# Non-local attention block with group normalization, batch normalization and residual

A Trainium2 kernel in raw Bass, and a series of changes to it. Each change is traced through the code, then its result is given.

Each of four images is worked as 256 tiles of a symmetric 4096 by 4096 product matrix, in 8 row blocks of 32 steps. Tensor makes products in the two halves of `fps`, and vector's `take_f` copies them into slots of `ring` while it gathers row and column maxima. Right tiles are exponentiated in `ring` and transposed by tensor; chunks above the diagonal are also spilled to DRAM and come back as left tiles, from which gpsimd subtracts `maxrow` before scalar exponentiates them. Every tile is then split into a high and a low part and multiplied into `yps`. Engines are ordered against each other by counted semaphores; `sps` is one PSUM area shared by several small tensor jobs, and `shared_free` makes tensor wait for the reader of the use listed just before.

## The inputs

The reference program's inputs, by name, type and shape:

~~~text
x: float32 [4, 256, 64, 64]
L0_conv_g_w: float32 [128, 256]
L0_conv_g_b: float32 [128]
L0_conv_W_w: float32 [256, 128]
L0_conv_W_b: float32 [256]
L0_conv_gamma: float32 [256]
L0_conv_beta: float32 [256]
~~~

## The kernel

This version passes the check below. Parts that the changes do not touch are left out, as marked.

~~~python
from contextlib import ExitStack
import concourse.bass as bass
from concourse import mybir
F32 = mybir.dt.float32
F32R = mybir.dt.float32r
ALU = mybir.AluOpType
ACT = mybir.ActivationFunctionType
AX = mybir.AxisListType
P = 128
B, C, N = 4, 256, 4096
CI = 128
K = C // P
W = 512
NB = N // W
T = W // P
TPB = NB * T
TILES = NB * TPB
X_CUTS = 2
GROUP = 8
GN_EPS, BN_EPS = 1e-5, 1e-5
SLOTS = 8
LBUFS = 5
HIS, LOS = 3, 2
LAG = 2
HEAD = 12
def pair(i, j):
    return i * NB - i * (i + 1) // 2 + (j - i - 1)
PAIRS = NB * (NB - 1) // 2
CHUNKS = [(j, c) for j in range(NB) for c in range(j, NB)]
CHUNK_NO = {jc: u for u, jc in enumerate(CHUNKS)}
SLOT = [0, 1, 2, 3, 4, 5, 6, 7,
        0, 1, 2, 3, 4, 5, 6,
        7, 0, 1, 2, 3, 4,
        5, 6, 7, 0, 1,
        2, 3, 4, 5,
        6, 7, 1,
        3, 2,
        3]
BEFORE = {u: max((v for v in range(u) if SLOT[v] == SLOT[u]), default=None) for u in range(len(CHUNKS))}
PRODUCTS = [(j, c, t) for j, c in CHUNKS for t in range(T)]
PRODUCT_NO = {jct: s for s, jct in enumerate(PRODUCTS)}
NPROD = len(PRODUCTS)
NLEFT = PAIRS * T
def plan_tiles(j):
    nr, nl = T * (NB - j), T * j
    end = 1 if j < NB - 1 else 0.12
    right = [(end * q / (nr - 1), j + q // T, q % T) for q in range(nr)]
    left = [(0.05 + 0.85 * (q + 0.5) / nl, q // T, q % T) for q in range(nl)]
    return [(c, r) for _, c, r in sorted(right + left)]
ORDER = [plan_tiles(j) for j in range(NB)]
def tile(p):
    j, i = divmod(p, TPB)
    c, r = ORDER[j][i]
    return j, c, r, c < j
LEFT = [p for p in range(TILES) if tile(p)[3]]
RIGHT = [p for p in range(TILES) if not tile(p)[3]]
LEFT_NO = {p: w for w, p in enumerate(LEFT)}
RIGHT_NO = {p: n for n, p in enumerate(RIGHT)}
LEFT_OF = {j: [w for w, p in enumerate(LEFT) if p // TPB == j] for j in range(1, NB)}
PE_SUMS = (NB - 2, NB - 1)
ADDED = [w for w, p in enumerate(LEFT) if p // TPB not in PE_SUMS]
NADD = len(ADDED)
HI_BUF = [p % HIS for p in range(TILES - 1)] + [1]
HI_BEFORE = [max(q for q in range(p - 2 * HIS, p) if HI_BUF[q % TILES] == HI_BUF[p]) for p in range(TILES)]
ADDS_AT = [[w for w in ADDED if min(LEFT[w] + 1, (LEFT[w] // TPB + 1) * TPB - 1) == p] for p in range(TILES)]
IN_PSUM = [p for p in range(TILES) if not tile(p)[3] or p // TPB in PE_SUMS]
PSUM_NO = {p: n for n, p in enumerate(IN_PSUM)}
def last_use(u):
    j, c = CHUNKS[u]
    return j * TPB + ORDER[j].index((c, T - 1))
def plan_products():
    at = {}
    for j in range(1, NB):
        n = T * (NB - j)
        steps = range((j - 1) * TPB, (j - 1) * TPB + 25)
        where = [s for s in steps if not tile(s)[3]]
        more = [s for s in steps if tile(s)[3]]
        lack = n - len(where)
        if lack > 0:
            where = sorted(where + [more[q * len(more) // lack] if more else steps[-1] for q in range(lack)])
        for q in range(n):
            c, t = j + q // T, q % T
            u = CHUNK_NO[j, c]
            step = where[q * len(where) // n]
            if BEFORE[u] is not None:
                step = max(step, last_use(BEFORE[u]) + 1 + (t // 2 if j == 1 else t))
            at[j, c, t] = min(step, j * TPB - 1)
    return at
PRODUCT_STEP = plan_products()
PRODUCTS_AT = [[x for x in PRODUCTS if PRODUCT_STEP.get(x) == s] for s in range(TILES)]
TAKE_STEP = {x: max(s, min(s + 1, x[0] * TPB - 3)) for x, s in PRODUCT_STEP.items()}
TAKES_AT = [[x for x in PRODUCTS if TAKE_STEP.get(x) == s] for s in range(TILES)]
COLS_STEP = {j: max(TAKE_STEP[x] for x in PRODUCTS if x[0] == j) for j in range(1, NB)}
ROWS_STEP = {j: min(COLS_STEP[j] + 1, j * TPB - 1) for j in range(1, NB)}
FIRST_EXP = -5
def plan_exps():
    at = {}
    for j, c in CHUNKS:
        merged = COLS_STEP[j] + 2 if j else 0
        for t in range(T):
            step = j * TPB + ORDER[j].index((c, 0)) - 7 + t
            at[j, c, t] = max(step, min(merged, j * TPB - LAG - 1)) if j else max(step, FIRST_EXP)
    return at
EXP_STEP = plan_exps()
assert all(s < j * TPB - LAG for j, s in COLS_STEP.items())
EXPS_AT = {s: [x for x in PRODUCTS if EXP_STEP[x] == s] for s in range(FIRST_EXP, TILES)}
EXP_NO = {x: n for n, x in enumerate(x for s in range(FIRST_EXP, TILES) for x in EXPS_AT[s])}
LAST_EXP = {j: max(EXP_NO[x] for x in EXP_NO if x[0] == j) for j in range(NB)}
SPILLS = {k: [u for u, (j, c) in enumerate(CHUNKS) if c > j and SLOT[u] == k] for k in range(SLOTS)}
LAST_IN_SLOT = {k: max(u for u in range(len(CHUNKS)) if SLOT[u] == k) for k in range(SLOTS)}
X_AT = (NB - 2) * TPB
STATS_AT = X_AT + 10
GROUP_AT = STATS_AT + NB
XN_AT = GROUP_AT + 4
NEXT_AT = XN_AT + 4
NEXT_PRODUCTS = {NEXT_AT + q: x for q, x in enumerate(PRODUCTS[:T * NB])}
assert max(NEXT_PRODUCTS) + 1 < TILES + FIRST_EXP
SPARE_FROM, SPARE_TO = last_use(LAST_IN_SLOT[0]) + 1, NEXT_AT
def plan_buffers():
    free = [0] * LBUFS + [SPARE_FROM] * T
    held = [None] * (LBUFS + T)
    buf, before, step = [], [], []
    for w, p in enumerate(LEFT):
        spare = p - 9 >= SPARE_FROM and p < SPARE_TO
        k = min(range(LBUFS + (T if spare else 0)), key=lambda k: (free[k], k))
        buf.append(k)
        before.append(held[k])
        step.append(max(p - 9, free[k]))
        held[k] = w
        free[k] = p + (-1 if w >= NADD else 2)
    return buf, before, step
LEFT_BUF, LEFT_BEFORE, LOAD_STEP = plan_buffers()
LOADS = {k: [w for w in range(NLEFT) if LEFT_BUF[w] == k] for k in range(LBUFS + T)}
SLOT_USE = [last_use(LAST_IN_SLOT[k]) for k in range(SLOTS)]
SLOT_USE[0] = max(LEFT[w] for w in range(NLEFT) if LEFT_BUF[w] >= LBUFS)
assert all(EXP_STEP[tile(LEFT[w])[1], tile(LEFT[w])[0], 0] < LEFT[LEFT_BEFORE[w]] - LAG
           for w in range(NLEFT) if LEFT_BEFORE[w] is not None)
SPILLS_AT = {}
for _u, (_j, _c) in enumerate(CHUNKS):
    if _c > _j:
        SPILLS_AT.setdefault(TAKE_STEP.get((_j, _c, T - 1), -1), []).append(_u)
INVERT_AT, TAKE_AT, SCALE_AT, WY_AT = 0, 1, 2, (5, 9)
G_AT = {T * (c - 1) - 1: c for c in range(2, NB)}
NEXT_G_AT = {TILES - 16 + 4 * c: c for c in range(2)}
assert all(s > p for s, c in NEXT_G_AT.items() for p in range(TILES) if tile(p)[1] <= c)
MAXROW_AT = {min(max(ROWS_STEP[j] + 2, LEFT[LEFT_OF[j - 1][-1]] - 1 if j > 1 else 0), LEFT[LEFT_OF[j][0]] - LAG - 1): j
             for j in range(1, NB)}
AHEAD = {s: min(w for w, p in enumerate(LEFT) if p > s + 6) for s in range(GROUP_AT + 2, max(NEXT_G_AT) + 1)}
FQ = 4
FW = N // FQ
PIECES = [(b, q) for b in range(B) for q in range(FQ)]
FIN_AT = {X_AT + 2 + 3 * q: (True, 2, q) for q in range(FQ)}
LAST_PRODUCT = max(max(PRODUCT_STEP.values()), SLOT_USE[0], SLOT_USE[1])
FIN_ORDER = [(True, q // FQ, q % FQ) for q in range(2 * FQ)] + [(False, q // FQ, q % FQ) for q in range(2 * FQ)]
# ... lines 155 to 175 left out
SHARED = {more: plan_shared(more) for more in (False, True)}
LAST_HEAD_G = max(c for s, c in G_AT.items() if s < HEAD)
def nonlocal_block(nc, x, wg, bg, ww, vec, out):
    spill = nc.dram_tensor("spill", [PAIRS, P, T, W], F32, kind="Internal").ap()
    yd = nc.dram_tensor("yd", [B, CI, N], F32, kind="Internal").ap()
    xd = x.rearrange("b (k p) n -> b p k n", p=P)
    outd = out.rearrange("b (k p) n -> b p k n", p=P)
    with ExitStack() as ctx:
        def sb(name, shape, dt=F32):
            return ctx.enter_context(nc.sbuf_tensor(name, shape, dt))
        def psum(name, shape):
            return ctx.enter_context(nc.psum_tensor(name, shape, F32))
        def sem(name):
            return ctx.enter_context(nc.semaphore(name))
        with ExitStack() as scope:
            def scoped(name, shape):
                return scope.enter_context(nc.sbuf_tensor(name, shape, F32R))
# ... lines 193 to 301 left out
        fin_scaled = sem("fin_scaled")
        fin_added = sem("fin_added")
        fin_out_first = [sem(f"fin_out_first{q}") for q in range(FQ)]
        fin_out = sem("fin_out")
        block = ctx.enter_context(nc.Block())
        def spill_count(n, u):
            mine = SPILLS[SLOT[u]]
            return n * (16 * len(mine)) + 16 * (mine.index(u) + 1)
        def left_at(w):
            k = LEFT_BUF[w]
            return lbuf[:, k, :] if k < LBUFS else ring[:, 0, k - LBUFS, :]
        def whole(p):
            return pps[:, PSUM_NO[p] % 2, :] if p in PSUM_NO else left_at(LEFT_NO[p])
        @block.sync
        def _(sp):
            def load_x(n, q):
                k, cut = divmod(q, X_CUTS)
                cols = slice(cut * (N // X_CUTS), (cut + 1) * (N // X_CUTS))
                sp.dma_start(xraw[:, k, cols], xd[bass.ds(n, 1), :, k, cols].rearrange("b p n -> p (b n)")
                             ).then_inc(x_in[q], 16)
            def send(n, u):
                sp.wait_ge(f_taken, n * NPROD + PRODUCT_NO[(*CHUNKS[u], T - 1)] + 1)
                sp.dma_start(spill[pair(*CHUNKS[u])], ring[:, SLOT[u], :, :]).then_inc(spilled[SLOT[u]], 16)
            def load_left(b, w):
                j, i, r, _ = tile(LEFT[w])
                v = LEFT_BEFORE[w]
                if v is None and LEFT_BUF[w] < LBUFS:
                    sp.wait_ge(spilled[SLOT[CHUNK_NO[i, j]]], spill_count(b, CHUNK_NO[i, j]))
                elif v is None:
                    sp.wait_ge(tile_used, b * TILES + SPARE_FROM)
                elif v < NADD:
                    sp.wait_ge(left_added, b * NADD + v + 1)
                else:
                    sp.wait_ge(left_exp, b * NLEFT + v + 1)
                sp.dma_start(left_at(w), spill[pair(i, j), :, r, :]).then_inc(loaded[LEFT_BUF[w]], 16)
            def store_y(b, j):
                sp.wait_ge(y_made, b * NB + j + 1)
                sp.dma_start(yd[bass.ds(b, 1), :, j * W:(j + 1) * W].rearrange("b p w -> p (b w)"), yn[:, :]
                             ).then_inc(y_stored, 16)
            def load_final(is_x, b, q):
                cols = slice(q * FW, (q + 1) * FW)
                if is_x:
                    sp.dma_start(fx[b][:, :, cols], xd[b, :, :, cols]
                                 ).then_inc(fin_x[b] if b < B - 1 else fin_x_last[q], 16)
                else:
                    sp.dma_start(fy[b][:, cols], yd[b, :, cols]).then_inc(fin_y[b], 16)
            def step(b, s, more, tail=False):
                if more and s == X_AT:
                    sp.wait_ge(tile_used, b * TILES + max(SLOT_USE[k] for k in range(SLOTS // 2, SLOTS)) + 1)
                    for q in range(K * X_CUTS):
                        load_x(b + 1, q)
                for w in range(NLEFT):
                    if LOAD_STEP[w] == s:
                        load_left(b, w)
                for u in SPILLS_AT.get(s, []):
                    send(b, u)
                if more and s - 1 in NEXT_PRODUCTS:
                    j, c, t = NEXT_PRODUCTS[s - 1]
                    if c > j and t == T - 1:
                        send(b + 1, CHUNK_NO[j, c])
                if s > TPB and s % TPB == SCALE_AT + 1:
                    store_y(b, s // TPB - 1)
                if tail and s == SCALE_AT + 2:
                    store_y(b - 1, NB - 1)
                if not more and s in FIN_AT:
                    is_x, n, q = FIN_AT[s]
                    if q == 0:
                        use = {(True, 2): SLOT_USE[4:8], (False, 0): SLOT_USE[0:2], (False, 1): SLOT_USE[2:4]}
                        if (is_x, n) in use:
                            sp.wait_ge(tile_used, b * TILES + max(use[is_x, n]) + 1)
                        if is_x and n == 0:
                            sp.wait_ge(f_made, B * NPROD)
                        if not is_x and n == 0:
                            sp.wait_ge(y_stored, (B - 1) * (16 * NB))
# ... lines 376 to 400 left out
            for f, (b, q) in enumerate(PIECES):
                cols = slice(q * FW, (q + 1) * FW)
                sp.wait_ge(fin_added, f + 1)
                sp.dma_start(outd[b, :, :, cols], fx[b][:, :, cols]
                             ).then_inc(fin_out if b > 0 else fin_out_first[q], 16)
                if b == 1:
                    sp.wait_ge(fin_out_first[q], 16)
# ... lines 408 to 410 left out
        def _(pool):
            def rstd(n):
                pool.wait_ge(gn_var, n + 1)
                nc.gpsimd.tensor_tensor(gst[:, 3, :], gst[:, 2, :], neghalf[:, :], ALU.pow).then_inc(gn_rstd, 1)
            def make_xl(n, c):
                cols = slice(c * W, (c + 1) * W)
                pool.wait_ge(xh_made, n * NB + c + 1)
                nc.gpsimd.tensor_tensor(xl[:, :, cols], xraw[:, :, cols], xh[:, :, cols].bitcast(F32),
                                        ALU.subtract).then_inc(xl_made, 1)
            def make_gl(b, c):
                pool.wait_ge(gh_made, b * NB + c + 1)
                nc.gpsimd.tensor_tensor(gl[:, c, :, :], lacc[:, :].rearrange("p (t c) -> p t c", t=T),
                                        gh[:, c, :, :].bitcast(F32), ALU.subtract).then_inc(gl_made, 1)
            def image(b, more):
                for c in range(len(NEXT_G_AT), NB):
                    make_gl(b, c)
                for w in range(NLEFT):
                    if more and w == AHEAD[GROUP_AT + 2]:
                        rstd(b + 1)
                    for c in range(NB):
                        if more and w == AHEAD[XN_AT + c]:
                            make_xl(b + 1, c)
                    for s, c in NEXT_G_AT.items():
                        if more and w == AHEAD[s]:
                            make_gl(b + 1, c)
                    j = tile(LEFT[w])[0]
                    if w == LEFT_OF[j][0]:
                        pool.wait_ge(maxrow_made, b * (NB - 1) + j)
                    mine = LOADS[LEFT_BUF[w]]
                    pool.wait_ge(loaded[LEFT_BUF[w]], b * (16 * len(mine)) + 16 * (mine.index(w) + 1))
                    nc.gpsimd.tensor_tensor(left_at(w), left_at(w), maxrow[:, :],
                                            ALU.subtract).then_inc(left_sub, 1)
            nc.gpsimd.memset(neghalf[:, :], -0.5)
            nc.gpsimd.memset(ones[:, :], 1.0)
            nc.gpsimd.memset(onesr[:, :].bitcast(F32), 1.0)
            nc.gpsimd.memset(ident[:, :], 0.0)
            nc.gpsimd.memset(gavg[:, :], 1.0 / GROUP).then_inc(zeroed, 1)
            pool.wait_ge(zeroed, 1)
            nc.gpsimd.affine_select(out=ident[:, :], in_=ident[:, :], compare_op=ALU.not_equal, fill=1.0, base=0,
                                    pattern=[[-1, P]], channel_multiplier=1)
            gv = gavg[:, :].rearrange("p (g c) -> p g c", c=GROUP)
            nc.gpsimd.affine_select(out=gv, in_=gv, compare_op=ALU.is_ge, fill=0.0, base=0,
                                    pattern=[[-GROUP, P // GROUP], [0, GROUP]], channel_multiplier=1).then_inc(zeroed, 1)
            pool.wait_ge(zeroed, 2)
            nc.gpsimd.affine_select(out=gv, in_=gv, compare_op=ALU.is_ge, fill=0.0, base=GROUP - 1,
                                    pattern=[[GROUP, P // GROUP], [0, GROUP]], channel_multiplier=-1
# ... lines 457 to 464 left out
            image(B - 1, False)
            pool.wait_ge(bn_var, 1)
            nc.gpsimd.tensor_tensor(bnp[:, 0, :], bnp[:, 0, :], neghalf[:, :], ALU.pow).then_inc(bn_rstd, 1)
        @block.scalar
        def _(act):
            def make_xh(n, c):
                act.wait_ge(xn_made, n * NB + c + 1)
                nc.scalar.copy(xh[:, :, c * W:(c + 1) * W], xraw[:, :, c * W:(c + 1) * W]).then_inc(xh_made, 1)
            def make_gh(b, c, first=False):
                if c in NEXT_G_AT.values() and not first:
                    act.wait_ge(tile_used, (b - 1) * TILES + max(p for p in range(TILES) if tile(p)[1] == c) + 1)
                act.wait_ge(g_added, b * NB + c + 1)
                nc.scalar.copy(gh[:, c, :, :], lacc[:, :].rearrange("p (t c) -> p t c", t=T)).then_inc(gh_made, 1)
            def exp_right(b, j, c, t):
                u = CHUNK_NO[j, c]
                if t == 0:
                    act.wait_ge(max_made, b * NB + j + 1)
                    if c > j:
                        act.wait_ge(spilled[SLOT[u]], spill_count(b, u))
                nc.scalar.activation(ring[:, SLOT[u], t, :], ring[:, SLOT[u], t, :], ACT.Exp,
                                     bias=nmax[:, j % 2, t:t + 1], accum_out=rsum[:, j % 2, t, c:c + 1]
                                     ).then_inc(right_exp, 1)
            def take_maxrow(b, j):
                act.wait_ge(rows_made, b * (NB - 1) + j)
                if j > 1:
                    act.wait_ge(left_sub, b * NLEFT + LEFT_OF[j][0])
                nc.scalar.copy(maxrow[:, :], sps).then_inc(maxrow_made, 1)
            def exp_left(b, p):
                w = LEFT_NO[p]
                act.wait_ge(left_sub, b * NLEFT + w + 1)
                if p in PSUM_NO:
                    act.wait_ge(lo_made, b * TILES + IN_PSUM[PSUM_NO[p] - 2] + 1)
                nc.scalar.activation(whole(p), left_at(w), ACT.Exp).then_inc(left_exp, 1)
            def split_hi(b, p, first=False):
                if tile(p)[3]:
                    act.wait_ge(left_exp, b * NLEFT + LEFT_NO[p] + 1)
                else:
                    act.wait_ge(turned, b * (TILES - NLEFT) + RIGHT_NO[p] + 1)
                if HI_BEFORE[p] >= 0 or not first:
                    act.wait_ge(tile_used, b * TILES + HI_BEFORE[p] + 1)
                nc.scalar.copy(phi[:, HI_BUF[p], :], whole(p)).then_inc(hi_made, 1)
            def take_sums(b, j):
                act.wait_ge(tile_used, b * TILES + LEFT[LEFT_OF[j][-1]] + 1)
                nc.scalar.copy(lacc[0:1, :], lps[0:1, :]).then_inc(row_taken, 1)
            def take_inverse(b, j):
                act.wait_ge(inverse_spread, b * NB + j + 1)
                if j > 0:
                    act.wait_ge(wy_made, b * (K * NB) + K * j)
                    act.wait_ge(y_stored, b * (16 * NB) + 16 * j)
                nc.scalar.copy(yn[:, :], lps).then_inc(inverse_taken, 1)
            def step(b, s, more, tail=False, first=False):
# ... lines 516 to 535 left out
                if more and s - TILES in EXPS_AT:
                    for x3 in EXPS_AT[s - TILES]:
                        exp_right(b + 1, *x3)
                if s - 1 in G_AT:
                    make_gh(b, G_AT[s - 1])
                if more and s - 1 in NEXT_G_AT:
                    make_gh(b + 1, NEXT_G_AT[s - 1])
                if j in PE_SUMS and i == TPB - 1 and j < NB - 1:
                    take_sums(b, j)
                if j >= 1 and i == TAKE_AT:
                    take_inverse(b, j - 1)
                if more and 0 <= s - XN_AT < NB:
                    make_xh(b + 1, s - XN_AT)
            act.wait_ge(consts_in, 16 * 4)
            nc.scalar.copy(wgh[:, :, :], wraw).then_inc(wg_hi, 1)
            for c in range(NB):
                make_xh(0, c)
            for c in NEXT_G_AT.values():
                make_gh(0, c, first=True)
# ... lines 555 to 582 left out
        def _(dve):
            def count_x(n, i):
                k, c = divmod(2 * i, NB)
                if c % (NB // X_CUTS) == 0:
                    dve.wait_ge(x_in[k * X_CUTS + c // (NB // X_CUTS)], n * 16 + 16)
                for cc in (c, c + 1):
                    last = nc.vector.bn_stats(bst[:, k, cc, :], xraw[:, k, cc * W:(cc + 1) * W])
                last.then_inc(counted, 1)
            def group(n, stage):
                if stage == 0:
                    dve.wait_ge(counted, n * NB + NB)
                    nc.vector.memset(gst[:, 3, :], 0.0)
                    for k in range(K):
                        last = nc.vector.bn_aggr(mv[:, k, :], bst[:, k, :, :])
                    last.then_inc(gn_in, 1)
                elif stage == 1:
                    dve.wait_ge(gn_avg, n * 2 + 1)
                    nc.vector.tensor_copy(gst[:, 0, :], sps[:, 0:K]).then_inc(gn_own, 1)
                    dve.wait_ge(gn_own, n * 3 + 1)
                    nc.vector.tensor_tensor(gst[:, 1, :], mv[:, :, 0], gst[:, 0, :], ALU.subtract).then_inc(gn_own, 1)
                    dve.wait_ge(gn_own, n * 3 + 2)
                    nc.vector.tensor_tensor(gst[:, 1, :], gst[:, 1, :], gst[:, 1, :], ALU.mult).then_inc(gn_own, 1)
                    dve.wait_ge(gn_own, n * 3 + 3)
                    nc.vector.tensor_tensor(gst[:, 1, :], gst[:, 1, :], mv[:, :, 1], ALU.add).then_inc(gn_in, 1)
                elif stage == 2:
                    dve.wait_ge(gn_avg, n * 2 + 2)
                    nc.vector.tensor_scalar(gst[:, 2, :], sps[:, K:2 * K], GN_EPS, None, ALU.add).then_inc(gn_var, 1)
                else:
                    dve.wait_ge(gn_rstd, n + 1)
                    nc.vector.tensor_tensor(gnp[:, bass.ds(n, 1), 0, :].rearrange("p b k -> p (b k)"), gst[:, 0, :],
                                            gst[:, 3, :], ALU.mult)
                    nc.vector.tensor_scalar(gnp[:, bass.ds(n, 1), 1, :].rearrange("p b k -> p (b k)"), gst[:, 3, :],
                                            1.0, None, ALU.add).then_inc(gnp_made, 1)
            def make_xn(n, c):
                cols = slice(c * W, (c + 1) * W)
                for k in range(K):
                    last = nc.vector.tensor_scalar(xraw[:, k, cols], xraw[:, k, cols], gst[:, 0, k:k + 1],
                                                   gst[:, 3, k:k + 1], ALU.subtract, ALU.mult)
                last.then_inc(xn_made, 1)
            def add_bias(n, c, first=False):
                dve.wait_ge(g_made, n * NB + c + 1)
                if c == len(NEXT_G_AT) and not first:
                    dve.wait_ge(left_summed, n * (NB - 1))
                elif c > 0:
                    dve.wait_ge(gl_made, n * NB + c)
                elif not first:
                    dve.wait_ge(left_summed, n * (NB - 1) - 1)
                nc.vector.tensor_tensor(lacc[:, :].rearrange("p (t c) -> p t c", t=T),
                                        sps.rearrange("p (t c) -> p t c", t=T),
                                        bgb[:, :].unsqueeze(1).broadcast_to([P, T, CI]), ALU.add).then_inc(g_added, 1)
            def take_f(n, j, c, t, before=True):
                s = PRODUCT_NO[j, c, t]
                u = CHUNK_NO[j, c]
                if t == 0:
                    if BEFORE[u] is not None:
                        dve.wait_ge(tile_used, n * TILES + last_use(BEFORE[u]) + 1)
                    else:
                        if before:
                            dve.wait_ge(tile_used, n * TILES + SLOT_USE[u] + 1 - TILES)
                        if u >= SLOTS // 2:
                            dve.wait_ge(xl_made, n * NB + NB)
                dve.wait_ge(f_made, n * NPROD + s + 1)
                src = fps[:, s % 2, :]
                last = nc.vector.tensor_scalar(ring[:, SLOT[u], t, :], src, 1.0, None, ALU.mult, ALU.max,
                                               accum_out=rowm[:, t, c:c + 1])
                if c > j:
                    cm = colmax[:, c - 1, :]
                    if j == 0 and t == 0:
                        last = nc.vector.tensor_copy(cm, src)
                    else:
                        if t > 0:
                            dve.wait_ge(f_taken, n * NPROD + s)
                        last = nc.vector.tensor_tensor(cm, src, cm, ALU.max)
                last.then_inc(f_taken, 1)
            def merge_max(n, j):
                own_max = rmax[:, j % 2, :]
                steps = n * (2 * NB - 1)
                dve.wait_ge(f_taken, n * NPROD + PRODUCT_NO[j, NB - 1, T - 1] + 1)
                if j == 0:
                    nc.vector.tensor_reduce(own_max, rowm[:, :, j:], AX.X, ALU.max).then_inc(max_own, 1)
                    dve.wait_ge(max_own, steps + 1)
                else:
                    nc.vector.tensor_reduce(mx[:, 0, :], rowm[:, :, j:], AX.X, ALU.max)
                    dve.wait_ge(cols_made, n * (NB - 1) + j)
                    nc.vector.tensor_reduce(mx[:, 1, :], sps.rearrange("p (t c) -> p t c", t=T),
                                            AX.X, ALU.max).then_inc(max_own, 1)
                    dve.wait_ge(max_own, steps + 2 * j)
                    nc.vector.tensor_tensor(own_max, mx[:, 0, :], mx[:, 1, :], ALU.max).then_inc(max_own, 1)
                    dve.wait_ge(max_own, steps + 2 * j + 1)
                nc.vector.tensor_scalar(nmax[:, j % 2, :], own_max, -1.0, None, ALU.mult).then_inc(max_made, 1)
            def split_lo(b, p, first=False):
                dve.wait_ge(hi_made, b * TILES + p + 1)
                if p >= LOS or not first:
                    dve.wait_ge(tile_used, b * TILES + p - LOS + 1)
                nc.vector.tensor_tensor(plo[:, p % LOS, :], whole(p), phi[:, HI_BUF[p], :].bitcast(F32),
                                        ALU.subtract).then_inc(lo_made, 1)
            def add_left(b, w):
                if w == LEFT_OF[LEFT[w] // TPB][0]:
                    if w == 0:
                        dve.wait_ge(gl_made, b * NB + NB)
                    else:
                        dve.wait_ge(left_summed, b * (NB - 1) + LEFT[w] // TPB - 1)
                    nc.vector.tensor_copy(lacc[:, :], left_at(w)).then_inc(left_added, 1)
                else:
                    dve.wait_ge(left_added, b * NADD + w)
                    nc.vector.tensor_tensor(lacc[:, :], left_at(w), lacc[:, :], ALU.add).then_inc(left_added, 1)
            def sum_right(b, j):
                dve.wait_ge(right_exp, b * NPROD + LAST_EXP[j] + 1)
                nc.vector.tensor_reduce(lsum[:, :], rsum[:, j % 2, :, j:], AX.X, ALU.add).then_inc(right_summed, 1)
            def invert(b, j):
                dve.wait_ge(right_summed, b * NB + j + 1)
                if j > 0:
                    dve.wait_ge(left_summed, b * (NB - 1) + j)
                    nc.vector.tensor_tensor(lsum[:, :], lps[:, 0:2 * T].rearrange("p (t o) -> p t o", o=2)[:, :, 0],
                                            lsum[:, :], ALU.add).then_inc(summed, 1)
                    dve.wait_ge(summed, b * (NB - 1) + j)
                nc.vector.reciprocal(linv[:, :], lsum[:, :]).then_inc(inverted, 1)
            def scale(b, j):
                dve.wait_ge(inverse_taken, b * NB + j + 1)
                nc.vector.tensor_tensor(yn[:, :], yps[:, j % 2, :], yn[:, :], ALU.mult).then_inc(y_made, 1)
            def count_wy(b, j, h):
                dve.wait_ge(wy_made, b * (K * NB) + K * j + h + 1)
                nc.vector.bn_stats(bns[:, h, bass.ds(b * NB + j, 1), :].rearrange("p n s -> p (n s)"), sps
                                   ).then_inc(wy_counted, 1)
            def step(b, p, more, tail=False, first=False):
                j, i = divmod(p, TPB)
                split_lo(b, p, first)
                for w in ADDS_AT[p]:
                    add_left(b, w)
                if p - 1 in G_AT:
                    add_bias(b, G_AT[p - 1], first)
                if more and p - 1 in NEXT_G_AT:
                    add_bias(b + 1, NEXT_G_AT[p - 1])
                if j >= 1 and i == INVERT_AT:
                    invert(b, j - 1)
                if more and 0 <= p - GROUP_AT < 4:
                    group(b + 1, p - GROUP_AT)
                for x3 in TAKES_AT[p]:
                    take_f(b, *x3)
                if j + 1 < NB and p == COLS_STEP[j + 1]:
                    merge_max(b, j + 1)
                if j >= 1 and i == SCALE_AT:
                    scale(b, j - 1)
                if j >= 1 and i - 1 in WY_AT:
                    count_wy(b, j - 1, WY_AT.index(i - 1))
                if tail and i == INVERT_AT + 1:
                    invert(b - 1, NB - 1)
                if tail and i == SCALE_AT + 1:
                    scale(b - 1, NB - 1)
                if tail and i - 1 in WY_AT:
                    count_wy(b - 1, NB - 1, WY_AT.index(i - 1))
# ... lines 734 to 799 left out
        def _(pe):
            last_image = B - 1
            def average(n, stage, first=False):
                if not first:
                    shared_free(n, "gn", 0, stage)
                pe.wait_ge(gn_in, n * 2 + stage + 1)
                nc.tensor.matmul(sps[:, K * stage:K * (stage + 1)], gavg[:, :], gst[:, 1, :] if stage else mv[:, :, 0],
                                 start=True, stop=True).then_inc(gn_avg, 1)
            def multiply(n, j, c, t, first=False):
                s = PRODUCT_NO[j, c, t]
                if j == 0 and t == 0:
                    pe.wait_ge(xl_made, n * NB + c + 1)
                if s >= 2 or not first:
                    pe.wait_ge(f_taken, n * NPROD + s - 1)
                rows = slice(j * W + t * P, j * W + (t + 1) * P)
                cols = slice(c * W, (c + 1) * W)
# ... lines 816 to 821 left out
            def make_g(b, c, first=False):
                if not first:
                    shared_free(b, "g", 0, c)
                elif c > 0:
                    pe.wait_ge(g_added, c)
                for r in range(T):
                    rows = slice(c * W + r * P, c * W + (r + 1) * P)
                    dst = sps[:, r * CI:(r + 1) * CI]
                    for k in range(K):
                        nc.tensor.matmul(dst, xh[:, k, rows], wgh[:, k, :], start=(k == 0), stop=False)
                        nc.tensor.matmul(dst, xh[:, k, rows], wgl[:, k, :], start=False, stop=False)
                        last = nc.tensor.matmul(dst, xl[:, k, rows], wgh[:, k, :], start=False, stop=(k == K - 1))
                last.then_inc(g_made, 1)
            def turn(b, p, first=False):
                j, c, r, left = tile(p)
                if left:
                    return
                pe.wait_ge(right_exp, b * NPROD + max(EXP_NO[j, c, t] for t in range(T)) + 1)
                n = PSUM_NO[p]
                if n >= 2:
                    pe.wait_ge(lo_made, b * TILES + IN_PSUM[n - 2] + 1)
                elif not first:
                    pe.wait_ge(lo_made, b * TILES + IN_PSUM[n - 2] + 1 - TILES)
                k = SLOT[CHUNK_NO[j, c]]
                for t in range(T):
                    last = nc.tensor.transpose(pps[:, n % 2, t * P:(t + 1) * P],
                                               ring[:, k, t, r * P:(r + 1) * P], ident[:, :])
                last.then_inc(turned, 1)
            def attend(b, p, first=False):
# ... lines 851 to 853 left out
                if j == 0 and r == 0:
                    pe.wait_ge(gl_made, b * NB + c + 1)
                pe.wait_ge(lo_made, b * TILES + p + 1)
                if i == 0 and j != 1 and not first:
                    pe.wait_ge(y_made, b * NB + j - 1)
                hi, lo = phi[:, HI_BUF[p], :], plo[:, p % LOS, :]
                nc.tensor.matmul(y, gh[:, c, r, :], hi, start=(i == 0), stop=False)
                nc.tensor.matmul(y, gl[:, c, r, :], hi, start=False, stop=False)
                last = nc.tensor.matmul(y, gh[:, c, r, :], lo, start=False, stop=(i == TPB - 1))
                if left and j in PE_SUMS:
                    w = LEFT_NO[p]
                    begin = w == LEFT_OF[j][0]
                    if begin:
                        pe.wait_ge(inverse_taken, b * NB + j)
                    nc.tensor.matmul(lps, onesr[:, :], hi, start=begin, stop=False)
                    last = nc.tensor.matmul(lps, onesr[:, :], lo, start=False, stop=(w == LEFT_OF[j][-1]))
                last.then_inc(tile_used, 1)
            def shared_free(n, kind, j, h=0):
                order = SHARED[not isinstance(n, int)]
                at = next(q for q, use in enumerate(order) if use[1:] == (kind, j, h))
                image = n - order[at][0]
                ahead, kind, j, h = order[at - 1] if at else (0, "g", 0, LAST_HEAD_G)
                n = image + ahead
                if kind == "g":
                    pe.wait_ge(g_added, n * NB + h + 1)
                elif kind == "cols":
                    pe.wait_ge(max_made, n * NB + j + 1)
                elif kind == "rows":
                    pe.wait_ge(maxrow_made, n * (NB - 1) + j)
                elif kind == "gn" and h == 1:
                    pe.wait_ge(gn_var, n + 1)
                elif kind == "wy":
                    pe.wait_ge(wy_counted, n * (K * NB) + K * j + h + 1)
            def turn_cols(b, j):
                shared_free(b, "cols", j)
                pe.wait_ge(f_taken, b * NPROD + PRODUCT_NO[j - 1, j, T - 1] + 1)
                for t in range(T):
                    last = nc.tensor.transpose(sps[:, t * P:(t + 1) * P], colmax[:, j - 1, t * P:(t + 1) * P],
                                               ident[:, :])
                last.then_inc(cols_made, 1)
            def spread_rows(b, j):
                shared_free(b, "rows", j)
                for t in range(T):
                    last = nc.tensor.matmul(sps[:, t * P:(t + 1) * P], rmax[:, j % 2, t:t + 1].broadcast_to([P, P]),
                                            ident[:, :], start=True, stop=True)
                last.then_inc(rows_made, 1)
            def sum_left(b, j):
                if j in PE_SUMS:
                    pe.wait_ge(row_taken, b * len(PE_SUMS) + PE_SUMS.index(j) + 1)
                    src, one = lacc[0:1, :], ones[0:1, :]
                else:
                    pe.wait_ge(left_added, b * NADD + LEFT_OF[j][-1] + 1)
                    pe.wait_ge(inverse_taken, b * NB + j)
                    src, one = lacc[:, :], ones[:, :]
                for t in range(T):
                    last = nc.tensor.matmul(lps[:, 2 * t:2 * t + 2], src[:, t * P:(t + 1) * P], one,
                                            start=True, stop=True)
                last.then_inc(left_summed, 1)
            def spread_inverse(b, j):
                pe.wait_ge(inverted, b * NB + j + 1)
                for t in range(T):
                    last = nc.tensor.matmul(lps[:, t * P:(t + 1) * P], linv[:, t:t + 1].broadcast_to([P, P]),
                                            ident[:, :], start=True, stop=True)
                last.then_inc(inverse_spread, 1)
            def project(b, j, h):
                pe.wait_ge(y_made, b * NB + j + 1)
                shared_free(b, "wy", j, h)
                nc.tensor.matmul(sps, wwt[:, h * P:(h + 1) * P], yn[:, :], start=True, stop=True
                                 ).then_inc(wy_made, 1)
            def step(b, p, more, tail=False, first=False):
# ... lines 924 to 930 left out
                if more and p in NEXT_PRODUCTS:
                    multiply(b + 1, *NEXT_PRODUCTS[p])
                attend(b, p, first)
                if 0 < j < NB - 1 and i == TPB - 1:
                    sum_left(b, j)
                if tail and i == INVERT_AT:
                    sum_left(b - 1, NB - 1)
                if tail and i == INVERT_AT + 1:
                    spread_inverse(b - 1, NB - 1)
                if j >= 1 and i == INVERT_AT:
                    spread_inverse(b, j - 1)
                if p in G_AT:
                    make_g(b, G_AT[p], first)
                if more and p in NEXT_G_AT:
                    make_g(b + 1, NEXT_G_AT[p])
                if j >= 1 and i in WY_AT:
                    project(b, j - 1, WY_AT.index(i))
                if tail and i in WY_AT:
                    project(b - 1, NB - 1, WY_AT.index(i))
# ... lines 950 to 953 left out
                if more and p - GROUP_AT in (0, 1):
                    average(b + 1, p - GROUP_AT)
            pe.wait_ge(consts_made, 1)
            for stage in range(2):
                average(0, stage, first=True)
            for x3 in PRODUCTS[:T * NB]:
                multiply(0, *x3, first=True)
            pe.wait_ge(wg_lo, 1)
            for c in NEXT_G_AT.values():
                make_g(0, c, first=True)
# ... lines 964 to 978 left out
            for f, (b, q) in enumerate(PIECES):
                if f == 0:
                    pe.wait_ge(wy_counted, B * K * NB)
                if f >= 2:
                    pe.wait_ge(fin_added, f - 1)
# ... lines 984 to 990 left out
_INS = ("x", "wg", "bg", "ww", "vec")
def kernel(x, L0_conv_g_w, L0_conv_g_b, L0_conv_W_w, L0_conv_W_b, L0_conv_gamma, L0_conv_beta):
# ... lines 993 to 1005 left out
    args = [nc.dram_tensor(f"{n}_dram", given[n].shape, F32, kind="ExternalInput").ap() for n in _INS]
    out = nc.dram_tensor("out_dram", (B, C, N), F32, kind="ExternalOutput").ap()
# ... lines 1008 to 1011 left out
~~~

## The check

Each version is built for the chip and then run in the instruction-level simulator with its race detector on. The run must end, and the outputs must be finite and agree with the reference within bounds. A version can fail by a data race (a PSUM bank conflict among them), a semaphore race, a deadlock, NaN or inf, wrong values, a read of memory that it has not written, or a refusal by the build. The simulator fills memory that was never written with NaN and refuses most reads of bytes that still belong to an earlier tile.

## Change 1, to the kernel above

This one passes the check and is taken as given; a later change starts from it.

~~~diff
--- before.py
+++ after.py
@@ -436,8 +436,9 @@
                     j = tile(LEFT[w])[0]
                     if w == LEFT_OF[j][0]:
                         pool.wait_ge(maxrow_made, b * (NB - 1) + j)
-                    mine = LOADS[LEFT_BUF[w]]
-                    pool.wait_ge(loaded[LEFT_BUF[w]], b * (16 * len(mine)) + 16 * (mine.index(w) + 1))
+                    if LEFT_BUF[w] is not None:
+                        mine = LOADS[LEFT_BUF[w]]
+                        pool.wait_ge(loaded[LEFT_BUF[w]], b * (16 * len(mine)) + 16 * (mine.index(w) + 1))
                     nc.gpsimd.tensor_tensor(left_at(w), left_at(w), maxrow[:, :],
                                             ALU.subtract).then_inc(left_sub, 1)
             nc.gpsimd.memset(neghalf[:, :], -0.5)
~~~

## Change 2, on top of change 1

~~~diff
--- before.py
+++ after.py
@@ -40,19 +40,29 @@
 PRODUCTS = [(j, c, t) for j, c in CHUNKS for t in range(T)]
 PRODUCT_NO = {jct: s for s, jct in enumerate(PRODUCTS)}
 NPROD = len(PRODUCTS)
-NLEFT = PAIRS * T
+def turned_self(j, c):
+    return c == j and 0 < j < NB - 1
 def plan_tiles(j):
-    nr, nl = T * (NB - j), T * j
-    end = 1 if j < NB - 1 else 0.12
-    right = [(end * q / (nr - 1), j + q // T, q % T) for q in range(nr)]
+    first = j + 1 if turned_self(j, j) else j
+    nr, nl = T * (NB - first), T * j
+    if j == NB - 1:
+        at = [0.04 * q for q in range(nr)]
+    elif j == NB - 2:
+        at = [0, 0.9, 0.95, 1]
+    else:
+        at = [q / (nr - 1) for q in range(nr)]
+    right = [(at[q], first + q // T, q % T) for q in range(nr)]
     left = [(0.05 + 0.85 * (q + 0.5) / nl, q // T, q % T) for q in range(nl)]
+    if first > j:
+        left += [(0.06 + 0.08 * q, j, q) for q in range(T)]
     return [(c, r) for _, c, r in sorted(right + left)]
 ORDER = [plan_tiles(j) for j in range(NB)]
 def tile(p):
     j, i = divmod(p, TPB)
     c, r = ORDER[j][i]
-    return j, c, r, c < j
+    return j, c, r, c < j or turned_self(j, c)
 LEFT = [p for p in range(TILES) if tile(p)[3]]
+NLEFT = len(LEFT)
 RIGHT = [p for p in range(TILES) if not tile(p)[3]]
 LEFT_NO = {p: w for w, p in enumerate(LEFT)}
 RIGHT_NO = {p: n for n, p in enumerate(RIGHT)}
@@ -78,13 +88,14 @@
         lack = n - len(where)
         if lack > 0:
             where = sorted(where + [more[q * len(more) // lack] if more else steps[-1] for q in range(lack)])
+        made = 0
         for q in range(n):
             c, t = j + q // T, q % T
             u = CHUNK_NO[j, c]
             step = where[q * len(where) // n]
             if BEFORE[u] is not None:
                 step = max(step, last_use(BEFORE[u]) + 1 + (t // 2 if j == 1 else t))
-            at[j, c, t] = min(step, j * TPB - 1)
+            at[j, c, t] = made = min(max(step, made), j * TPB - 1)
     return at
 PRODUCT_STEP = plan_products()
 PRODUCTS_AT = [[x for x in PRODUCTS if PRODUCT_STEP.get(x) == s] for s in range(TILES)]
@@ -96,6 +107,8 @@
 def plan_exps():
     at = {}
     for j, c in CHUNKS:
+        if turned_self(j, c):
+            continue
         merged = COLS_STEP[j] + 2 if j else 0
         for t in range(T):
             step = j * TPB + ORDER[j].index((c, 0)) - 7 + t
@@ -103,13 +116,14 @@
     return at
 EXP_STEP = plan_exps()
 assert all(s < j * TPB - LAG for j, s in COLS_STEP.items())
-EXPS_AT = {s: [x for x in PRODUCTS if EXP_STEP[x] == s] for s in range(FIRST_EXP, TILES)}
+EXPS_AT = {s: [x for x in PRODUCTS if EXP_STEP.get(x) == s] for s in range(FIRST_EXP, TILES)}
 EXP_NO = {x: n for n, x in enumerate(x for s in range(FIRST_EXP, TILES) for x in EXPS_AT[s])}
+NEXP = len(EXP_NO)
 LAST_EXP = {j: max(EXP_NO[x] for x in EXP_NO if x[0] == j) for j in range(NB)}
 SPILLS = {k: [u for u, (j, c) in enumerate(CHUNKS) if c > j and SLOT[u] == k] for k in range(SLOTS)}
 LAST_IN_SLOT = {k: max(u for u in range(len(CHUNKS)) if SLOT[u] == k) for k in range(SLOTS)}
 X_AT = (NB - 2) * TPB
-STATS_AT = X_AT + 10
+STATS_AT = X_AT + 8
 GROUP_AT = STATS_AT + NB
 XN_AT = GROUP_AT + 4
 NEXT_AT = XN_AT + 4
@@ -121,6 +135,11 @@
     held = [None] * (LBUFS + T)
     buf, before, step = [], [], []
     for w, p in enumerate(LEFT):
+        if turned_self(*tile(p)[:2]):
+            buf.append(None)
+            before.append(None)
+            step.append(None)
+            continue
         spare = p - 9 >= SPARE_FROM and p < SPARE_TO
         k = min(range(LBUFS + (T if spare else 0)), key=lambda k: (free[k], k))
         buf.append(k)
@@ -132,7 +151,7 @@
 LEFT_BUF, LEFT_BEFORE, LOAD_STEP = plan_buffers()
 LOADS = {k: [w for w in range(NLEFT) if LEFT_BUF[w] == k] for k in range(LBUFS + T)}
 SLOT_USE = [last_use(LAST_IN_SLOT[k]) for k in range(SLOTS)]
-SLOT_USE[0] = max(LEFT[w] for w in range(NLEFT) if LEFT_BUF[w] >= LBUFS)
+SLOT_USE[0] = max(LEFT[w] for w in range(NLEFT) if LEFT_BUF[w] is not None and LEFT_BUF[w] >= LBUFS)
 assert all(EXP_STEP[tile(LEFT[w])[1], tile(LEFT[w])[0], 0] < LEFT[LEFT_BEFORE[w]] - LAG
            for w in range(NLEFT) if LEFT_BEFORE[w] is not None)
 SPILLS_AT = {}
@@ -308,6 +327,9 @@
             mine = SPILLS[SLOT[u]]
             return n * (16 * len(mine)) + 16 * (mine.index(u) + 1)
         def left_at(w):
+            j, c, row, _ = tile(LEFT[w])
+            if turned_self(j, c):
+                return ring[:, SLOT[CHUNK_NO[j, c]], row, :]
             k = LEFT_BUF[w]
             return lbuf[:, k, :] if k < LBUFS else ring[:, 0, k - LBUFS, :]
         def whole(p):
@@ -688,8 +710,9 @@
                     dve.wait_ge(left_added, b * NADD + w)
                     nc.vector.tensor_tensor(lacc[:, :], left_at(w), lacc[:, :], ALU.add).then_inc(left_added, 1)
             def sum_right(b, j):
-                dve.wait_ge(right_exp, b * NPROD + LAST_EXP[j] + 1)
-                nc.vector.tensor_reduce(lsum[:, :], rsum[:, j % 2, :, j:], AX.X, ALU.add).then_inc(right_summed, 1)
+                dve.wait_ge(right_exp, b * NEXP + LAST_EXP[j] + 1)
+                first = j + 1 if turned_self(j, j) else j
+                nc.vector.tensor_reduce(lsum[:, :], rsum[:, j % 2, :, first:], AX.X, ALU.add).then_inc(right_summed, 1)
             def invert(b, j):
                 dve.wait_ge(right_summed, b * NB + j + 1)
                 if j > 0:
@@ -837,7 +860,7 @@
                 j, c, r, left = tile(p)
                 if left:
                     return
-                pe.wait_ge(right_exp, b * NPROD + max(EXP_NO[j, c, t] for t in range(T)) + 1)
+                pe.wait_ge(right_exp, b * NEXP + max(EXP_NO[j, c, t] for t in range(T)) + 1)
                 n = PSUM_NO[p]
                 if n >= 2:
                     pe.wait_ge(lo_made, b * TILES + IN_PSUM[n - 2] + 1)
@@ -881,7 +904,9 @@
                     pe.wait_ge(max_made, n * NB + j + 1)
                 elif kind == "rows":
                     pe.wait_ge(maxrow_made, n * (NB - 1) + j)
-                elif kind == "gn" and h == 1:
+                elif kind == "gn" and h == 0:
+                    pe.wait_ge(gn_own, n * 3 + 1)
+                elif kind == "gn":
                     pe.wait_ge(gn_var, n + 1)
                 elif kind == "wy":
                     pe.wait_ge(wy_counted, n * (K * NB) + K * j + h + 1)
~~~

The change handles inner diagonal chunks as left tiles read from `ring`, replans tiles and products, moves `STATS_AT` two steps earlier, and adds a `gn_own` wait. Two things are to be checked: whether the order of `average`, `turn_cols` and `spread_rows` on `sps` lets every `shared_free` wait be met, and whether gpsimd's in-place subtraction on a diagonal tile follows `take_f`'s write.

`GROUP_AT` is 208, so the stages of `average` stand in tensor's steps 208 and 209. Diagonal tiles at `0.06 + 0.08 * q` end chunk (6, 6) at step 203; the products of (7, 7) come in steps 204, 205, 206 and 209, `COLS_STEP[7]` is 210 and `ROWS_STEP[7]` 211. Stage 0 follows the `project` of step 201, counted by vector in step 202. Stage 1 waits for `gn_own` and `gn_in` from vector's step 209. `turn_cols` waits for `gn_var`, which vector gives in step 210 from the `gn_avg` of step 209. `spread_rows` waits for `max_made` of step 210. `take_maxrow` in scalar's step 219 is awaited on tensor only by `project` in step 229. Every wait looks back, so all can be met.

The diagonal's `take_f` increments `f_taken` on the `tensor_scalar` that writes `ring`. `merge_max` waits for `f_taken` through (j, 7, 3) before `max_made`; `spread_rows`, `take_maxrow` and then gpsimd's `maxrow_made` wait follow in a chain. The in-place subtraction therefore finds the written tile.

Verdict: it passes the check.

Result: the version passed the check.

## Change 3, on top of change 2

~~~diff
--- before.py
+++ after.py
@@ -52,9 +52,9 @@
     else:
         at = [q / (nr - 1) for q in range(nr)]
     right = [(at[q], first + q // T, q % T) for q in range(nr)]
-    left = [(0.05 + 0.85 * (q + 0.5) / nl, q // T, q % T) for q in range(nl)]
+    left = [(0.06 + 0.84 * (q + 0.5) / nl, q // T, q % T) for q in range(nl)]
     if first > j:
-        left += [(0.06 + 0.08 * q, j, q) for q in range(T)]
+        left += [((0.13 if j == 1 else 0.07) + 0.035 * q, j, q) for q in range(T)]
     return [(c, r) for _, c, r in sorted(right + left)]
 ORDER = [plan_tiles(j) for j in range(NB)]
 def tile(p):
@@ -88,34 +88,36 @@
         lack = n - len(where)
         if lack > 0:
             where = sorted(where + [more[q * len(more) // lack] if more else steps[-1] for q in range(lack)])
-        made = 0
+        made = [0, 0]
         for q in range(n):
             c, t = j + q // T, q % T
             u = CHUNK_NO[j, c]
             step = where[q * len(where) // n]
             if BEFORE[u] is not None:
                 step = max(step, last_use(BEFORE[u]) + 1 + (t // 2 if j == 1 else t))
-            at[j, c, t] = made = min(max(step, made), j * TPB - 1)
+            at[j, c, t] = min(max(step, made[-1], made[-2] + 1), j * TPB - 1)
+            made.append(at[j, c, t])
     return at
 PRODUCT_STEP = plan_products()
 PRODUCTS_AT = [[x for x in PRODUCTS if PRODUCT_STEP.get(x) == s] for s in range(TILES)]
 TAKE_STEP = {x: max(s, min(s + 1, x[0] * TPB - 3)) for x, s in PRODUCT_STEP.items()}
 TAKES_AT = [[x for x in PRODUCTS if TAKE_STEP.get(x) == s] for s in range(TILES)]
 COLS_STEP = {j: max(TAKE_STEP[x] for x in PRODUCTS if x[0] == j) for j in range(1, NB)}
-ROWS_STEP = {j: min(COLS_STEP[j] + 1, j * TPB - 1) for j in range(1, NB)}
+MERGE_STEP = {j: COLS_STEP[j] + (1 if j > 1 else 0) for j in range(1, NB)}
+ROWS_STEP = {j: MERGE_STEP[j] + 1 for j in range(1, NB)}
 FIRST_EXP = -5
 def plan_exps():
     at = {}
     for j, c in CHUNKS:
         if turned_self(j, c):
             continue
-        merged = COLS_STEP[j] + 2 if j else 0
+        merged = MERGE_STEP[j] + 2 if j else 0
         for t in range(T):
             step = j * TPB + ORDER[j].index((c, 0)) - 7 + t
             at[j, c, t] = max(step, min(merged, j * TPB - LAG - 1)) if j else max(step, FIRST_EXP)
     return at
 EXP_STEP = plan_exps()
-assert all(s < j * TPB - LAG for j, s in COLS_STEP.items())
+assert all(s < j * TPB - LAG for j, s in MERGE_STEP.items())
 EXPS_AT = {s: [x for x in PRODUCTS if EXP_STEP.get(x) == s] for s in range(FIRST_EXP, TILES)}
 EXP_NO = {x: n for n, x in enumerate(x for s in range(FIRST_EXP, TILES) for x in EXPS_AT[s])}
 NEXP = len(EXP_NO)
@@ -159,6 +161,7 @@
     if _c > _j:
         SPILLS_AT.setdefault(TAKE_STEP.get((_j, _c, T - 1), -1), []).append(_u)
 INVERT_AT, TAKE_AT, SCALE_AT, WY_AT = 0, 1, 2, (5, 9)
+LATE = [int(j + 1 not in PE_SUMS) for j in range(NB)]
 G_AT = {T * (c - 1) - 1: c for c in range(2, NB)}
 NEXT_G_AT = {TILES - 16 + 4 * c: c for c in range(2)}
 assert all(s > p for s, c in NEXT_G_AT.items() for p in range(TILES) if tile(p)[1] <= c)
@@ -381,9 +384,10 @@
                     j, c, t = NEXT_PRODUCTS[s - 1]
                     if c > j and t == T - 1:
                         send(b + 1, CHUNK_NO[j, c])
-                if s > TPB and s % TPB == SCALE_AT + 1:
-                    store_y(b, s // TPB - 1)
-                if tail and s == SCALE_AT + 2:
+                j, i = divmod(s, TPB)
+                if j >= 1 and i == SCALE_AT + LATE[j - 1] + 1:
+                    store_y(b, j - 1)
+                if tail and s == SCALE_AT + LATE[NB - 1] + 1:
                     store_y(b - 1, NB - 1)
                 if not more and s in FIN_AT:
                     is_x, n, q = FIN_AT[s]
@@ -710,9 +714,8 @@
                     dve.wait_ge(left_added, b * NADD + w)
                     nc.vector.tensor_tensor(lacc[:, :], left_at(w), lacc[:, :], ALU.add).then_inc(left_added, 1)
             def sum_right(b, j):
-                dve.wait_ge(right_exp, b * NEXP + LAST_EXP[j] + 1)
-                first = j + 1 if turned_self(j, j) else j
-                nc.vector.tensor_reduce(lsum[:, :], rsum[:, j % 2, :, first:], AX.X, ALU.add).then_inc(right_summed, 1)
+                dve.wait_ge(right_exp, b * NPROD + LAST_EXP[j] + 1)
+                nc.vector.tensor_reduce(lsum[:, :], rsum[:, j % 2, :, j:], AX.X, ALU.add).then_inc(right_summed, 1)
             def invert(b, j):
                 dve.wait_ge(right_summed, b * NB + j + 1)
                 if j > 0:
@@ -737,15 +740,15 @@
                     add_bias(b, G_AT[p - 1], first)
                 if more and p - 1 in NEXT_G_AT:
                     add_bias(b + 1, NEXT_G_AT[p - 1])
-                if j >= 1 and i == INVERT_AT:
+                if j >= 1 and i == INVERT_AT + LATE[j - 1]:
                     invert(b, j - 1)
                 if more and 0 <= p - GROUP_AT < 4:
                     group(b + 1, p - GROUP_AT)
                 for x3 in TAKES_AT[p]:
                     take_f(b, *x3)
-                if j + 1 < NB and p == COLS_STEP[j + 1]:
+                if j + 1 < NB and p == MERGE_STEP[j + 1]:
                     merge_max(b, j + 1)
-                if j >= 1 and i == SCALE_AT:
+                if j >= 1 and i == SCALE_AT + LATE[j - 1]:
                     scale(b, j - 1)
                 if j >= 1 and i - 1 in WY_AT:
                     count_wy(b, j - 1, WY_AT.index(i - 1))
@@ -963,7 +966,7 @@
                     sum_left(b - 1, NB - 1)
                 if tail and i == INVERT_AT + 1:
                     spread_inverse(b - 1, NB - 1)
-                if j >= 1 and i == INVERT_AT:
+                if j >= 1 and i == INVERT_AT + LATE[j - 1]:
                     spread_inverse(b, j - 1)
                 if p in G_AT:
                     make_g(b, G_AT[p], first)
~~~

The change respaces left tiles and products, adds `MERGE_STEP` and `LATE` to shift the maximum merge and the inversion, and edits the count and columns in `sum_right`. Two things are to be checked: whether vector and tensor reach `invert` and `spread_inverse` in steps that satisfy each other's waits, and whether `sum_right` awaits a count that `right_exp` reaches and reads only written columns of `rsum`.

`LATE[j]` is 1 except for j = 5 and 6. Vector calls `invert(b, j - 1)` and tensor `spread_inverse(b, j - 1)` under one condition, i equal to `INVERT_AT + LATE[j - 1]`; the tail pair stands at `INVERT_AT + 1` on both. `spread_inverse` waits for `inverted`. `invert` waits for `right_summed` and, for j > 0, for `left_summed`, which `sum_left` gives in the last step of the row block before, or for row block 7 in the tail's step 0. Neither looks at a later step of the other, so these steps agree.

`plan_exps` skips the chunks of `turned_self`, leaving `NEXP` at 120 against `NPROD` 144. `exp_right` writes `rsum[:, j % 2, t, c:c + 1]`. In image 0, `sum_right(0, 1)` waits for `LAST_EXP[1] + 1`, which is reached, and reduces `rsum[:, j % 2, :, j:]`, columns 1 to 7 of the odd half. Chunks (1, 2) to (1, 7) fill columns 2 to 7. Column 1 of that half belongs to chunk (1, 1) alone, and its exponentials are skipped.

A second fault comes later: `b * NPROD` is zero in image 0, yet in image 3 row block 7 asks for 552 of 480 increments. Before that, vector has read `rsum` bytes that were never written.

Verdict: it reads memory that it has not written, or goes out of bounds.

Result: the version read memory that it had not written, or went out of bounds.

~~~text
RuntimeError: Attempt to read data for sbuf tensor rsum (id: 40) accessed memory that's partially uninitialized
~~~

## Change 4, on top of change 2

~~~diff
--- before.py
+++ after.py
@@ -54,7 +54,7 @@
     right = [(at[q], first + q // T, q % T) for q in range(nr)]
     left = [(0.05 + 0.85 * (q + 0.5) / nl, q // T, q % T) for q in range(nl)]
     if first > j:
-        left += [(0.06 + 0.08 * q, j, q) for q in range(T)]
+        left += [(0.05 + 0.05 * q, j, q) for q in range(T)]
     return [(c, r) for _, c, r in sorted(right + left)]
 ORDER = [plan_tiles(j) for j in range(NB)]
 def tile(p):
@@ -904,9 +904,7 @@
                     pe.wait_ge(max_made, n * NB + j + 1)
                 elif kind == "rows":
                     pe.wait_ge(maxrow_made, n * (NB - 1) + j)
-                elif kind == "gn" and h == 0:
-                    pe.wait_ge(gn_own, n * 3 + 1)
-                elif kind == "gn":
+                elif kind == "gn" and h == 1:
                     pe.wait_ge(gn_var, n + 1)
                 elif kind == "wy":
                     pe.wait_ge(wy_counted, n * (K * NB) + K * j + h + 1)
~~~

The change places the diagonal tiles closer together in `plan_tiles` and removes the `gn_own` wait from `shared_free`. Two things are to be checked: whether whatever next writes `sps` after stage 0 of `average` is ordered after vector's copy of `sps[:, 0:K]`, and whether `take_maxrow` in its `MAXROW_AT` step can complete before the first diagonal tile needs `maxrow`.

`GROUP_AT` is 208, so stage 0 of `average` stands in tensor's step 208 and stage 1 in step 209. Chunk (6, 6) ends at step 200, the last product of (7, 7) is in step 209, `COLS_STEP[7]` is 210 and `ROWS_STEP[7]` 211. The next writer of `sps` is therefore stage 1. It waits for `gn_in` at `n * 2 + 2`, an increment on vector's add, and that add follows the wait for `gn_own` at `n * 3 + 1`, which counts the copy of `sps[:, 0:K]`. The copy is complete before stage 1 writes. `turn_cols` then waits for `gn_var`, counted on the second read.

`LEFT` includes the diagonal tiles, so the bound `LEFT[LEFT_OF[j][0]] - LAG - 1` is taken from them. The first left tiles are 34 and 65 for j = 1 and 2, with `take_maxrow` in steps 31 and 62 and `ROWS_STEP` at 30 and 60. For j = 3 to 6 the products end by step 32(j - 1) + 24, so `ROWS_STEP` is at most 32(j - 1) + 26, against a bound of 32(j - 1) + 30. `take_maxrow` finds its rows made and stands ahead of the first diagonal `exp_left`.

Verdict: it passes the check.

Result: the version passed the check.

## Change 5, on top of change 2

~~~diff
--- before.py
+++ after.py
@@ -52,9 +52,9 @@
     else:
         at = [q / (nr - 1) for q in range(nr)]
     right = [(at[q], first + q // T, q % T) for q in range(nr)]
-    left = [(0.05 + 0.85 * (q + 0.5) / nl, q // T, q % T) for q in range(nl)]
+    left = [(0.06 + 0.84 * (q + 0.5) / nl, q // T, q % T) for q in range(nl)]
     if first > j:
-        left += [(0.06 + 0.08 * q, j, q) for q in range(T)]
+        left += [((0.13 if j == 1 else 0.07) + 0.035 * q, j, q) for q in range(T)]
     return [(c, r) for _, c, r in sorted(right + left)]
 ORDER = [plan_tiles(j) for j in range(NB)]
 def tile(p):
@@ -88,14 +88,15 @@
         lack = n - len(where)
         if lack > 0:
             where = sorted(where + [more[q * len(more) // lack] if more else steps[-1] for q in range(lack)])
-        made = 0
+        made = [0, 0]
         for q in range(n):
             c, t = j + q // T, q % T
             u = CHUNK_NO[j, c]
             step = where[q * len(where) // n]
             if BEFORE[u] is not None:
                 step = max(step, last_use(BEFORE[u]) + 1 + (t // 2 if j == 1 else t))
-            at[j, c, t] = made = min(max(step, made), j * TPB - 1)
+            at[j, c, t] = min(max(step, made[-1], made[-2] + 1), j * TPB - 1)
+            made.append(at[j, c, t])
     return at
 PRODUCT_STEP = plan_products()
 PRODUCTS_AT = [[x for x in PRODUCTS if PRODUCT_STEP.get(x) == s] for s in range(TILES)]
~~~

The change shifts the left and diagonal tiles in `plan_tiles` and limits `plan_products` to two products of a row block per step. Two things are to be checked: whether the new `PRODUCT_STEP` keeps `multiply` and `take_f` in one order with reachable `f_taken` waits, and whether `MAXROW_AT` still falls after `spread_rows` and before the first left tile of each row block.

`at[j, c, t]` is never below `made[-1]`, so product steps rise in the order of `PRODUCTS`. `TAKE_STEP` does not fall as that step rises, and both step lists are filled in that order, so `multiply` and `take_f` share it. `multiply` of product s waits for the take of product s - 2. `made[-2] + 1` puts s at least one step after s - 2, whose take is at most one step after it; row block 2 has (2, 4) in steps 46, 47, 47, 48, and row block 1 ends with 28, 28, 29, 29 and takes in 29. Vector's step p reaches its takes after `split_lo(b, p)`, which needs `tile_used` only through tile p - 2. The waits are reachable.

`ROWS_STEP` is 30 and 60 for j = 1 and 2, `take_maxrow` stands in steps 32 and 62, and the first left tiles are 35 and 66. For j = 3 to 6, `ROWS_STEP` is at most 32(j - 1) + 26 and the bound at least 32(j - 1) + 30. For j = 7 the steps are 211 and 219, with first left tile 226. Each `take_maxrow` lies between its two neighbours.

Verdict: it passes the check.

Result: the version passed the check.

## Change 6, to the kernel above

~~~diff
--- before.py
+++ after.py
@@ -109,7 +109,7 @@
 SPILLS = {k: [u for u, (j, c) in enumerate(CHUNKS) if c > j and SLOT[u] == k] for k in range(SLOTS)}
 LAST_IN_SLOT = {k: max(u for u in range(len(CHUNKS)) if SLOT[u] == k) for k in range(SLOTS)}
 X_AT = (NB - 2) * TPB
-STATS_AT = X_AT + 10
+STATS_AT = X_AT + 8
 GROUP_AT = STATS_AT + NB
 XN_AT = GROUP_AT + 4
 NEXT_AT = XN_AT + 4
~~~

The change moves `STATS_AT`, and with it the next image's statistics, normalization and first products, two steps earlier. Two things are to be checked: whether the `tile_used` count that `take_f` awaits before overwriting a `ring` slot is one tensor can reach at that point, and whether both `average` stages keep an order with `turn_cols` and `spread_rows` that protects `sps`.

`NEXT_AT` becomes 216, so tensor issues product (0, c, 0) of the next image in step 216 + 4c, ahead of that step's `attend`. `take_f` waits for `tile_used` through `SLOT_USE[c]`. Slot 0's spare use is bounded by `p < SPARE_TO`, tile 215. Slot 2 ends with (6, 7) at tile 223, one step before the product of step 224. Slot 3 ends with (7, 7) at tile 229, while its product is in step 228. In step 229 `multiply` of (0, 3, 1) needs only the take of (0, 2, 3), and `attend` needs `lo_made` from `split_lo`, the first call of vector's step 229. Vector takes a product in the step after its multiplication, the step in which sync tests `s - 1 in NEXT_PRODUCTS`. The other slots end by tile 191. Every count is reachable.

`GROUP_AT` is 208: the stages of `average` run in steps 208 and 209, after the `project` of step 201. `COLS_STEP[7]` is 212 and `ROWS_STEP[7]` 213. Stage 1's `gn_in` wait follows vector's copy of `sps[:, 0:K]`. `turn_cols` waits for `gn_var`, counted on vector's second read, and `spread_rows` for `max_made`. `sps` stays protected.

Verdict: it passes the check.

Result: the version passed the check.

## Change 7, on top of change 2

~~~diff
--- before.py
+++ after.py
@@ -54,7 +54,7 @@
     right = [(at[q], first + q // T, q % T) for q in range(nr)]
     left = [(0.05 + 0.85 * (q + 0.5) / nl, q // T, q % T) for q in range(nl)]
     if first > j:
-        left += [(0.06 + 0.08 * q, j, q) for q in range(T)]
+        left += [(0.05 + 0.05 * q, j, q) for q in range(T)]
     return [(c, r) for _, c, r in sorted(right + left)]
 ORDER = [plan_tiles(j) for j in range(NB)]
 def tile(p):
@@ -123,7 +123,7 @@
 SPILLS = {k: [u for u, (j, c) in enumerate(CHUNKS) if c > j and SLOT[u] == k] for k in range(SLOTS)}
 LAST_IN_SLOT = {k: max(u for u in range(len(CHUNKS)) if SLOT[u] == k) for k in range(SLOTS)}
 X_AT = (NB - 2) * TPB
-STATS_AT = X_AT + 8
+STATS_AT = X_AT + 10
 GROUP_AT = STATS_AT + NB
 XN_AT = GROUP_AT + 4
 NEXT_AT = XN_AT + 4
@@ -904,9 +904,7 @@
                     pe.wait_ge(max_made, n * NB + j + 1)
                 elif kind == "rows":
                     pe.wait_ge(maxrow_made, n * (NB - 1) + j)
-                elif kind == "gn" and h == 0:
-                    pe.wait_ge(gn_own, n * 3 + 1)
-                elif kind == "gn":
+                elif kind == "gn" and h == 1:
                     pe.wait_ge(gn_var, n + 1)
                 elif kind == "wy":
                     pe.wait_ge(wy_counted, n * (K * NB) + K * j + h + 1)
~~~

The change places the diagonal tiles closer together, moves `STATS_AT` two steps later, and removes the `gn_own` wait from `shared_free`. Two things are to be checked: whether every `shared_free` wait between `turn_cols`, `spread_rows` and the two `average` stages can be met at its step, and whether vector's copy of `sps[:, 0:K]` is ordered before the next write to `sps`.

Chunk (6, 6) ends at step 200, and the products of (7, 7) fall in steps 201, 202, 203 and 209. `COLS_STEP[7]` is 210, `ROWS_STEP[7]` 211, `GROUP_AT` 210, and `average` is the last call in tensor's `step`. `sps` thus serves `turn_cols`, stage 0, `spread_rows`, stage 1. Stage 0 waits for `max_made`, given in vector's step 210. Stage 1 waits for `take_maxrow(b, 7)` in scalar's step 219, which cannot come while vector's step 212 lacks stage 1's `gn_avg`. That wait cannot be met, but it stands behind `spread_rows`.

`spread_rows` finds "gn" with h = 0 before it, and no branch of `shared_free` covers that use, so it waits for nothing. Vector's `tensor_copy(gst[:, 0, :], sps[:, 0:K])` runs in step 211, after `split_lo`; even `lo_made` of tile 211 comes before it. No count that tensor has awaited includes the copy.

The first matmul of `spread_rows` writes `sps[:, 0:128]`, the same bank and partitions. The Trainium skill's page "PSUM — Partial Sum Buffer" calls two engines on one bank and quadrant at once a collision, reads included. Tensor's write races vector's read of the group mean.

Verdict: it fails with a data race.

Result: the version failed with a data race.

~~~text
PsumBankConflict: PSUM bank conflict (core 0): PE WRITE(bank) and the earlier DVE READ(bank) both use PSUM bank 7, partitions 0-31, and nothing orders them: the earlier instruction is DVE instruction #684 and engine PE is only synchronized with DVE instructions through #683. Two engines may not access one 2048-byte PSUM bank within the same 32-partition quadrant at the same time, reads included and whether or not their bytes overlap (here partitions 0-127 on DVE and 0-127 on PE): the bank is one single-ported RAM per partition and the hardware does not arbitrate. On trn2 the NEFF runs to completion and NRT reports TRAINIUM_NC_ERROR_TYPE_PSUM_COLLISION (NRT_EXEC_COMPLETED_WITH_ERR, code 1004), a colliding read can return corrupted data and a colliding Activation or DVE write is mostly dropped; measured for every pairing of a PE write, an Activation read or write and a DVE read or write in one block, clean across quadrants and across banks. Order the two with a semaphore wait, or put them on different banks. (neuron-cc's scheduler fences such pairs, in a pass concourse does not run; Tile serializes the accesses to each PSUM bank.)
[cut]
~~~
